# A change to a kernel

A Trainium2 kernel in raw Bass. Each change is traced through the code before it is run; then its result is given, and at the end why.

## The inputs

From the reference program:

~~~python
kernel_name = 'mk_flamingo_gated_d1_seqx_r4_f1c723'
~~~

The reference program's inputs, by name, type and shape:

~~~text
x: float32 [4, 512, 512]
ctx_1024: float32 [4, 512, 256]
g_xattn: float32 [1]
g_ffn: float32 [1]
L0_xattn_Wq: float32 [128, 256]
L0_xattn_bq: float32 [128]
L0_xattn_Wk: float32 [128, 256]
L0_xattn_bk: float32 [128]
L0_ffn_gate_w: float32 [64, 512]
L0_ffn_w_gate: float32 [64, 512, 352]
L0_ffn_w_up: float32 [64, 512, 352]
L0_ffn_w_down: float32 [64, 352, 512]
L0_ffn_sh_gate: float32 [704, 512]
L0_ffn_sh_up: float32 [704, 512]
L0_ffn_sh_down: float32 [512, 704]
~~~

## The kernel

This version passes the check below. Parts that the changes do not touch are left out, as marked.

~~~python
import concourse.bass as bass
from concourse import mybir
from contextlib import ExitStack
P = 128
B, L, H, C, D = 4, 512, 512, 256, 128
T = B * L
E, F, TOPK, CAP = 64, 352, 6, 128
NT = T // P
NTB = L // P
FSH = 2 * F
ROW = H + E
GU = 4 * F
WALL = 2 * GU + 3 * H
ROWS = T + P
EPS = 1e-5
FP = mybir.dt.float32
FR = mybir.dt.float32r
I32 = mybir.dt.int32
ALU = mybir.AluOpType
ACT = mybir.ActivationFunctionType
AX = mybir.AxisListType
BF = mybir.dt.bfloat16
HF = mybir.dt.float16
SLOTS = E * CAP
NOSLOT = 2 * SLOTS
RING = 6
FOUND = -2.0e38
ABSENT = 3.0e38
FKS = [128, 128, F - 256]
EARLY = [0, 4, 8, 12, 13, 14]
LOOPED = 6
LISTS = 2
NXG = 4
NOB = 4
UNITS = {"G": slice(0, GU), "U": slice(GU, 2 * GU), "D": slice(2 * GU, WALL)}
PIECES = {"G": [(P, 0, GU)], "U": [(P, GU, 2 * GU)],
          "D": [(P, 2 * GU, 2 * GU + 2 * H), (FKS[2], 2 * GU + 2 * H, WALL)]}
def plan_jobs():
    jobs = [("s", t, h) for t in EARLY for h in range(2)]
    lead = len(jobs)
    rest = [("s", t, h) for t in range(NT) if t not in EARLY for h in range(2)]
    n = len(rest)
    for e in range(E):
        jobs.append(("e", e, 0))
        if rest and (e + 1) * n // (E - 8) > n - len(rest):
            jobs.append(rest.pop(0))
    assert not rest
    return jobs, lead
class Plan:
    def __init__(self):
        self.jobs, self.lead = plan_jobs()
        jobs = self.jobs
        self.job_of = {j[1]: n for n, j in enumerate(jobs) if j[0] == "e"}
# ... lines 54 to 60 left out
        self.out_no, k = {}, 0
# ... lines 62 to 66 left out
        self._results()
        self.lists_at = self.lead - LISTS
        self._units()
        self._fetches()
    def _results(self):
        late = [n for n in self.out_no if n >= self.lead and self.jobs[n][0] == "s"]
        assert len(late) % 2 == 0
        self.kept = {a: b for a, b in zip(late[0::2], late[1::2])}
        self.pair = {b: a for a, b in self.kept.items()}
        ring = [n for n in self.out_no if n >= LOOPED and n not in self.kept]
        self.ring_no = {n: i for i, n in enumerate(ring)}
        self.before = {b: a for b, a in zip(ring[NOB:], ring)}
        self.before.update({b: a for b, a in zip(late[2::2], late[0::2])})
        self.started, self.added, k = {}, {}, 0
        for n in self.out_no:
            if n in self.kept:
                continue
            self.started[n] = k
            k += 2 if n in self.pair else 1
            self.added[n] = k
            if n in self.pair:
                self.added[self.pair[n]] = k
        assert k == self.outs
    def place(self, n):
        kind, k, _ = self.jobs[n]
        if n < self.lead:
            return (0, 1, 2)[k - (NT - NTB)] if k >= NT - NTB else None
        return k % 2 if kind == "e" else 2
    def x_no(self, n):
        return EARLY.index(self.jobs[n][1]) + 1 if n < self.lead else len(EARLY) + self.src_no[n] + 1
    def _units(self):
        up_, down_ = [(e, u) for e in range(E) for u in ("G", "U")], [(e, "D") for e in range(E)]
        def may(unit, n, behind):
            e, u = unit
            if e < 2:
                return n >= LOOPED if e == 0 else n > self.lists_at
            return self.job_of[e - 2] + (1 if u == "D" else -behind) <= n - 1
        def due(unit):
            return self.job_of[unit[0]] + (unit[1] == "D")
# ... lines 106 to 135 left out
    def turns(self, n):
        s = self.src_no[n + 1] if self.lead <= n + 1 < len(self.jobs) else None
        return s if s is not None and self.first_use[s] == n + 1 else None
    def wset(self, n):
        j = self.jobs[n]
        return j[2] if j[0] == "s" else 2 + j[1]
def build(nc, x, xtr, ctxt, gx, gf, wq, bq, wk, bk, gw, wg, wu, wd, sg, su, sd, cst, y, rows):
    ctx = ExitStack()
    plan = Plan()
    jobs, NJ = plan.jobs, len(plan.jobs)
    def sb(stack, name, shape, dt=FP):
        return stack.enter_context(nc.sbuf_tensor(name, shape, dt))
    def sem(name):
        return ctx.enter_context(nc.semaphore(name))
    ident = sb(ctx, "ident", [P, P])[:, :]
    SWH = [sb(ctx, f"SWH{s}", [P, WALL], FR) for s in range(2)]
    SWL = [sb(ctx, f"SWL{s}", [P, WALL], FR) for s in range(2)]
    with ExitStack() as split:
        RA = [sb(split, f"RA{s}", [P, WALL]) for s in range(2)]
    with ExitStack() as early:
        xrh = sb(early, "xrh", [P, 512], FR)
        xrl = sb(early, "xrl", [P, 512], FR)
        l2T = [sb(early, f"l2T{i}", [P, 512]) for i in range(2)]
        sge = sb(early, "sge", [P, F])
        hge = sb(early, "hge", [P, 384])
        hEh = sb(early, "hEh", [P, 384], FR)
        hEl = sb(early, "hEl", [P, 384], FR)
        obe = sb(early, "obe", [P, H])
    RW = [sb(ctx, f"RW{s}", [P, WALL]) for s in range(2)]
    idx = sb(ctx, "idx", [P, E], I32)
    wc = sb(ctx, "wc", [P, NXG])
    tg2 = sb(ctx, "tg2", [P, 4])
    tgx, tgf = tg2[:, 2:3], tg2[:, 3:4]
    PS = [ctx.enter_context(nc.psum_tensor(f"PS{i}", [P, 512], FP)) for i in range(8)]
    actx = ExitStack()
    xs0 = sb(actx, "xs0", [P, NTB, H])
    cx1 = sb(actx, "cx1", [P, 2, L])
    wqs = sb(actx, "wqs", [P, 2, D])
    wks = sb(actx, "wks", [P, 2, D])
    QT = sb(actx, "QT", [P, L])
    KT = sb(actx, "KT", [P, L])
# ... lines 177 to 184 left out
    r2 = sb(actx, "r2", [P, RING, ROW])
# ... lines 186 to 191 left out
    spare, tok1 = cs[:, 2 * P + E:2 * P + E + 1], cs[:, 2 * P + E + 1:]
# ... lines 193 to 207 left out
    key = sb(actx, "key", [P, 3, E])
    li = sb(actx, "li", [P, 2, E])
    acc_of = lambda tile: li[:, tile % 2, :]
    xt = sb(actx, "xt", [P, 4, L])
    actx.close()
    WH, WL = [None, None], [None, None]
    XG = [sb(ctx, f"XG{i}", [P, ROW]) for i in range(NXG)]
# ... lines 215 to 225 left out
    def mixed(b, i):
        return (i,) if b < B - 1 else ((0, 1), (2,), (3,), ())[i]
    def mix_bank(b, i):
        return 4 if i % 2 == 0 or 0 < b < B - 1 else 6 if b == 0 else 2
    def energy_bank(b, m):
        return 2 if b else (2, 4, 6, 7)[m]
    def turn_order(b):
        return (0, 1, 2, 3) if b < 2 else (2, 0, 1, 3)
    def turn_no(b, m):
        return 4 * b + turn_order(b).index(m) + 1
    def turn_bank(b, m):
        return (0, 1, 2, 4)[m]
    f32 = lambda ap: ap.bitcast(FP)
    def dest(w):
        return (SWH[w], SWL[w]) if w < 2 else (WH[w % 2], WL[w % 2])
    def raw_of(w):
        return RA[w] if w < 2 else RW[1 - w % 2]
    def x_of(n):
        if n < LOOPED:
            return xrh, xrl
        return xTh[plan.place(n)], xTl[plan.place(n)]
    def x_of_tile(tile):
        if tile >= NT - NTB:
            return XG[tile - (NT - NTB)][:, 0:512]
        return l2T[tile % 2][:, :]
    def split_of_tile(tile):
        if tile >= NT - NTB:
            return xTh[tile - (NT - NTB)], xTl[tile - (NT - NTB)]
        return xrh, xrl
    def h_of(n):
        return (sge, hge, hEh, hEl) if n < LOOPED else (sgl, hg, hTh, hTl)
    def out_of(n):
        if n < LOOPED:
            return obe
        return kept if n in plan.kept else ob[plan.ring_no[n] % NOB]
    def banks_of(n):
        return (5, 3) if n < LOOPED else (2 + 2 * (n % 2), 3 + 2 * (n % 2))
    in_x = [sem(f"in_x{i}") for i in range(2)]
    in_ctx = [sem(f"in_ctx{i}") for i in range(2)]
    in_xt = sem("in_xt")
    in_w, in_cst, in_g, in_gw = (sem(f"in_{n}") for n in ("w", "cst", "g", "gw"))
    raw = {(u, i): sem(f"raw{u}{i}") for u in "GUD" for i in range(2)}
    out_z = sem("out_z")
    out_x = [sem(f"out_x{i}") for i in range(2)]
    out_row = [sem(f"out_row{i}") for i in range(RING)]
    xg = [sem(f"xg{i}") for i in range(NXG)]
    xh = [sem(f"xh{i}") for i in range(NXG)]
    acc = sem("acc")
    pe_pj, pe_en, pe_ta, pe_xm, pe_t2, pe_lg, pe_ps, pe_li, pe_tg, pe_gu, pe_th, pe_dn = (
        sem(f"pe_{n}") for n in ("pj", "en", "ta", "xm", "t2", "lg", "ps", "li", "tg", "gu", "th", "dn"))
    (act_tg, act_lT, act_qk, act_ex, act_at, act_AT, act_xc, act_n2, act_l2, act_lg, act_oe, act_sc, act_wh, act_xT, act_si,
     act_hT, act_wc, act_ob) = (sem(f"act_{n}") for n in ("tg", "lT", "qk", "ex", "at", "AT", "xc", "n2", "l2", "lg", "oe", "sc",
                                                  "wh", "xT", "si", "hT", "wc", "ob"))
    (dve_z, dve_c, dve_st1, dve_st2, dve_mv1, dve_mv2, dve_rs, dve_mx, dve_rc, dve_AT, dve_x2, dve_v8, dve_nm,
     dve_mr, dve_mk, dve_pk, dve_key, dve_k8, dve_di, dve_ci, dve_ex, dve_oc, dve_list, dve_rr, dve_ix, dve_sw, dve_wl, dve_xT, dve_hg, dve_hT,
     dve_pad, dve_gt) = (sem(f"dve_{n}") for n in (
         "z", "c", "st1", "st2", "mv1", "mv2", "rs", "mx", "rc", "AT", "x2", "v8", "nm", "mr", "mk", "pk",
         "key", "k8", "di", "ci", "ex", "oc", "list", "rr", "ix", "sw", "wl", "xT", "hg", "hT", "pad", "gt"))
# ... lines 284 to 287 left out
    def raw_in(w, u):
        return (32 if u == "D" else 16) * (w // 2 + 1)
    def high_no(w, u):
        return 3 * w + "GUD".index(u) + 1 if w < 2 else 7 + plan.unit_no[w - 2, u]
    def low_dve(w, u):
        return plan.unit_no[w - 2, u] + 1
    low_dve_early = {(0, "U"): 1, (1, "G"): 2, (1, "U"): 3}
    low_pool_early = {(0, "G"): 1, (0, "D"): 2, (1, "D"): 3}
    def low_pool(w, u):
        return low_pool_early[w, u]
    def wait_low(g, w, u):
        if (w, u) in low_dve_early:
            g.wait_ge(dve_sw, low_dve_early[w, u])
        elif w >= 2:
            g.wait_ge(dve_wl, low_dve(w, u))
        if (w, u) in low_pool_early:
            g.wait_ge(pool_wl, low_pool(w, u))
    def wait_first(g, b):
        if b < 2:
            g.wait_ge(pool_rs1, 9 * (b + 1))
        else:
            g.wait_ge(pool_rsb, 9 * (b - 1))
    def wait_second(g, b):
        if b == 0:
            g.wait_ge(pool_rs2, 8)
        elif b < B - 1:
            g.wait_ge(pool_rsb, 9 * b)
        else:
            g.wait_ge(dve_rs, 13)
    def wait_row(g, tile):
        g.wait_ge(out_row[tile % RING], 16 * (tile // RING + 1))
    def wait_fetched(g, s):
        kind = plan.srcs[s][0]
        count = sum(plan.srcs[r][0] == kind for r in range(s % NXG, s + 1, NXG))
        g.wait_ge((xg if kind == "e" else xh)[s % NXG], 16 * count)
    def wait_x(g, tile):
        g.wait_ge(act_l2, tile + 1)
        if tile in EARLY:
            g.wait_ge(dve_xT, EARLY.index(tile) + 1)
    def wait_turned(g, s):
        g.wait_ge(pe_tg, s + 1)
        g.wait_ge(act_xT, len(EARLY) + s + 1)
    def over_raw(g, w):
        g.wait_ge(act_wh, 3 * w + 3)
        g.wait_ge(dve_sw, 2 * w + 1)
        g.wait_ge(pool_wl, w + 2)
    def over_early(g):
        g.wait_ge(pe_lg, NT - NTB)
        g.wait_ge(pe_dn, LOOPED)
        g.wait_ge(acc, 16 * (LOOPED // 2))
    def over_small(g):
        g.wait_ge(pe_ta, 4 * B)
        g.wait_ge(pe_en, 4 * B)
        g.wait_ge(pe_pj, 2 * B)
        g.wait_ge(out_z, 32)
    def over_x(g):
        g.wait_ge(act_n2, 4 * (B - 1))
        g.wait_ge(out_x[0], 32)
    def over_first(g):
        g.wait_ge(pe_xm, 4 * B)
        g.wait_ge(act_n2, 4 * B)
        g.wait_ge(out_x[1], 32)
    def over_second(g):
        g.wait_ge(pe_lg, NT)
        g.wait_ge(pe_ps, NT)
        g.wait_ge(pool_sc, NT)
        for i in range(RING):
            wait_row(g, NT - 1 - i)
        g.wait_ge(in_gw, 16)
        g.wait_ge(in_cst, 32)
        g.wait_ge(pe_li, NT)
        g.wait_ge(pool_lT, 4 * B)
        g.wait_ge(dve_ix, 2)
    def sync(sp):
        def load_x(b):
            if b >= 2:
                sp.wait_ge(act_n2, 4 * (b - 1))
                sp.wait_ge(out_x[b % 2], 16)
            sp.dma_start(xs[b % 2][:, :, :], x[b].rearrange("(i p) n -> p i n", p=P)).then_inc(in_x[b % 2], 16)
        def load_xt(b):
            if b:
                sp.wait_ge(pool_lT, 4 * b)
            sp.dma_start(xt[:, :, :], xtr[b].rearrange("(c p) l -> p c l", p=P)).then_inc(in_xt, 16)
        def load_ctx(b):
            if b >= 2:
                sp.wait_ge(pe_pj, 2 * (b - 1))
            sp.dma_start(cxs[b % 2][:, :, :], ctxt[b].rearrange("(k p) n -> p k n", p=P)).then_inc(in_ctx[b % 2], 16)
        def load_raw(w, u):
            t = raw_of(w)
            if w >= 4:
                wait_low(sp, w - 2, u)
            elif w >= 2 and u == "G":
                if w == 2:
                    over_raw(sp, 1)
                else:
                    over_early(sp)
            if w < 2:
                cols = slice(w * F, (w + 1) * F)
                g_, u_, d_ = sg[:, cols], su[:, cols], sd[w * F:(w + 1) * F, :]
            else:
                g_, u_, d_ = wg[w - 2], wu[w - 2], wd[w - 2]
            s = raw[u, w % 2]
            if u in "GU":
                src = (g_ if u == "G" else u_).rearrange("(p k) f -> p k f", k=4)
                sp.dma_start(t[:, UNITS[u]].rearrange("p (k f) -> p k f", k=4), src).then_inc(s, 16)
            else:
                o = 2 * GU
                sp.dma_start(t[:, o:o + 2 * H], d_[0:256, :].rearrange("(p k) n -> p (k n)", k=2)).then_inc(s, 16)
                sp.dma_start(t[0:FKS[2], o + 2 * H:o + 3 * H], d_[256:F, :]).then_inc(s, 16)
        def store_x(b):
            sp.wait_ge(dve_x2, 4 * b + 4)
            sp.dma_start(y[b * L:(b + 1) * L, :].rearrange("(i p) n -> p i n", p=P),
                         xs[b % 2][:, :, :]).then_inc(out_x[b % 2], 16)
        def store_row(tile):
            sp.wait_ge(pool_sc, tile + 1)
            sp.dma_start(rows[tile * P:(tile + 1) * P, :], r2[:, tile % RING, :]).then_inc(out_row[tile % RING], 16)
        load_ctx(0)
        sp.dma_start(wqs[:, :, :], wq.rearrange("(k p) d -> p k d", p=P)).then_inc(in_w, 16)
        sp.dma_start(wks[:, :, :], wk.rearrange("(k p) d -> p k d", p=P)).then_inc(in_w, 16)
        sp.dma_start(bqk[:, 0:1], bq).then_inc(in_w, 16)
        sp.dma_start(bqk[:, 1:2], bk).then_inc(in_w, 16)
        load_xt(0)
        load_ctx(1)
        load_x(0)
        load_raw(0, "G")
        load_x(1)
        sp.wait_ge(dve_z, 1)
        sp.dma_start(y[T:ROWS, :], r2[:, RING - 1, 0:H]).then_inc(out_z, 16)
        sp.dma_start(rows[T:ROWS, :], r2[:, RING - 1, :]).then_inc(out_z, 16)
        for w, u in ((0, "U"), (0, "D")):
            load_raw(w, u)
        load_xt(1)
        for w, u in ((1, "G"), (1, "U"), (1, "D")):
            load_raw(w, u)
        for b in range(B):
            if b + 2 < B:
                load_ctx(b + 2)
            if b >= 2:
# ... lines 426 to 448 left out
    def tensor(pe):
        def project(b, k):
            if k == 0:
                pe.wait_ge(in_ctx[b % 2], 16 * (b // 2 + 1))
                pe.wait_ge(in_w, 64)
            if b == 3:
                pe.wait_ge(dve_hg, 2)
            elif b:
                pe.wait_ge(act_qk, 2 * (b - 1) + k + 1)
            w = (wqs, wks)[k]
            for c in range(2):
                t = pe.matmul(PS[(5, 3)[k]][:, :], w[:, c, :], cxs[b % 2][:, c, :], start=(c == 0), stop=(c == 1))
            t.then_inc(pe_pj, 1)
        def energy(b, m):
            pe.wait_ge(act_qk, 2 * b + 2)
            if b:
                pe.wait_ge(act_ex, 4 * b + m)
            pe.matmul(PS[energy_bank(b, m)][:, :], QT[:, m * P:(m + 1) * P], KT[:, :], start=True, stop=True).then_inc(pe_en, 1)
        def transpose_at(b, m):
            pe.wait_ge(act_at, 4 * b + m + 1)
            if m == 0 and b >= 2:
                wait_x(pe, 4 * (b - 1) - 1)
            elif m == 2 and b:
                pe.wait_ge(act_ex, 4 * b + 4)
            elif m == 3 and b:
                pe.wait_ge(dve_x2, 4 * b)
            for c in range(4):
                t = pe.transpose(PS[turn_bank(b, m)][:, c * P:(c + 1) * P], At[:, m, c * P:(c + 1) * P], ident)
            t.then_inc(pe_ta, 1)
# ... lines 478 to 501 left out
        def route_transpose(b, i):
            tile = 4 * b + i
            pe.wait_ge(act_n2, tile + 1)
            if tile:
                wait_x(pe, tile - 1)
            for c in range(4):
                t = pe.transpose(PS[0][:, c * P:(c + 1) * P], r2[:, tile % RING, c * P:(c + 1) * P], ident)
            t.then_inc(pe_t2, 1)
        def route_logits(b, i):
            tile = 4 * b + i
            pe.wait_ge(act_l2, tile + 1)
            if tile:
                pe.wait_ge(dve_key, tile)
            else:
                pe.wait_ge(in_gw, 16)
            if tile >= 2:
                pe.wait_ge(dve_list, tile - 1)
            for c in range(4):
                t = pe.matmul(logits, x_of_tile(tile)[:, c * P:(c + 1) * P], gws[:, c, :], start=(c == 0), stop=(c == 3))
            t.then_inc(pe_lg, 1)
        def route_slots(b, i):
            tile = 4 * b + i
            j = tile % 2
            pe.wait_ge(dve_mk, tile + 1)
            if tile:
                pe.wait_ge(pool_run, tile)
            else:
                pe.wait_ge(dve_c, 3)
            pe.matmul(places, tri[:, :], mk[:, j, :], start=True, stop=False)
            pe.matmul(places, ones[:, :], run[:, tile % 4, :], start=False, stop=True).then_inc(pe_ps, 1)
        def enlist(b, i, read):
            tile = 4 * b + i
            pe.wait_ge(dve_oc, tile + 1)
            pe.wait_ge(act_oe, tile + 1)
            pe.wait_ge(act_lg, read)
            if tile:
                pe.wait_ge(dve_list, tile)
            for k in range(TOPK):
                t = pe.matmul(lists, oc[:, k, :], oe[:, k, :], start=(k == 0), stop=(k == TOPK - 1))
            t.then_inc(pe_li, 1)
        def x_transposes(s):
            wait_fetched(pe, s)
            pe.wait_ge(dve_xT, len(EARLY) + s)
            if s == 0:
                wait_x(pe, NT - 1)
            for c in range(4):
                t = pe.transpose(PS[0][:, c * P:(c + 1) * P], XG[s % NXG][:, c * P:(c + 1) * P], ident)
            t.then_inc(pe_tg, 1)
# ... lines 550 to 597 left out
        def h_transposes(n):
            hg_ = h_of(n)[1]
            pe.wait_ge(dve_hg, n + 1)
            if n == 0 or n == LOOPED:
                pe.wait_ge(dve_pad, 1 + n // LOOPED)
            pairs = hg_[:, 0:2 * P].rearrange("p (m k) -> p k m", k=2)
            for c in range(3):
                t = pe.transpose(PS[1][:, c * P:(c + 1) * P], pairs[:, c, :] if c < 2 else hg_[:, 2 * P:3 * P], ident)
            t.then_inc(pe_th, 1)
        def down(n):
            w = plan.wset(n)
            wh, wl = dest(w)
            _, _, hh, hl = h_of(n)
            bank = plan.dbank[n]
            pe.wait_ge(dve_hT, n + 1)
            if w >= 2 or n < 2:
                wait_low(pe, w, "D")
            if plan.first[n]:
                before = [m for m in range(n) if plan.final[m] and plan.dbank[m] == bank]
                if before:
                    pe.wait_ge(act_ob, plan.out_no[before[-1]] + 1)
                elif bank == 7:
                    pe.wait_ge(dve_ix, 2)
            k = 0
            for c in range(3):
                m = FKS[c]
                o = 2 * GU + c * H
                for a, w_ in ((hh, wh), (hh, wl), (hl, wh)):
                    k += 1
                    t = pe.matmul(PS[bank][:, :], a[0:m, c * P:(c + 1) * P], w_[0:m, o:o + H],
                                  start=(k == 1 and plan.first[n]), stop=(k == 9 and plan.final[n]))
            t.then_inc(pe_dn, 1)
        project(0, 0)
        project(0, 1)
        for m in range(NTB):
            energy(0, m)
        transpose_at(0, 0)
        project(1, 0)
        transpose_at(0, 1)
        project(1, 1)
        transpose_at(0, 2)
        transpose_at(0, 3)
# ... lines 640 to 684 left out
        for n in range(LOOPED, NJ + 1):
# ... lines 686 to 696 left out
                enlist(b, 0, 4 * b + 2)
                route_slots(b, 1)
            elif i <= 3:
                enlist(b, i - 1, 4 * b + i + 1)
                route_slots(b, i)
            elif i == 4:
                enlist(b, 3, NT)
            if n == plan.lead - 1:
                x_transposes(plan.turns(n))
            if i >= 2:
                down(n - 1)
            if n < NJ:
                h_transposes(n)
            if 0 < i < 3:
                route_logits(b, i + 1)
    def scalar(act):
        def lT_high(b, i):
            if i == 0:
                act.wait_ge(in_xt, 16 * (b + 1))
            if b:
                act.wait_ge(pe_xm, 4 * (b - 1) + i + 1)
            cols = slice(i * P, (i + 1) * P)
            act.activation(lTh[:, :, cols], xt[:, :, cols], ACT.Copy).then_inc(act_lT, 1)
        def project(b, k):
            act.wait_ge(pe_pj, 2 * b + k + 1)
            if b == 0:
                act.wait_ge(in_w, 64)
            else:
                act.wait_ge(pe_en, 4 * b)
            act.activation((QT, KT)[k][:, :], PS[(5, 3)[k]][:, :], ACT.Identity, bias=bqk[:, k:k + 1]).then_inc(act_qk, 1)
        def exponent(b, m):
            act.wait_ge(pe_en, 4 * b + m + 1)
            act.wait_ge(dve_mx, 4 * b + m + 1)
            if b:
                act.wait_ge(pe_ta, 4 * b)
            act.activation(At[:, m, :], PS[energy_bank(b, m)][:, :], ACT.Exp, bias=sm[:, 0, m:m + 1],
                           accum_out=sm[:, 1, m:m + 1]).then_inc(act_ex, 1)
        def normalise(b, m):
            act.wait_ge(dve_rc, 4 * b + m + 1)
            act.activation(At[:, m, :], At[:, m, :], ACT.Copy, scale=sm[:, 2, m:m + 1]).then_inc(act_at, 1)
        def at_high(b, m):
            act.wait_ge(pe_ta, turn_no(b, m))
            if b:
                act.wait_ge(pe_xm, 4 * b)
            src = PS[turn_bank(b, m)][:, :].rearrange("p (c m) -> p c m", c=4)
            act.activation(ATh[:, :, m * P:(m + 1) * P], src, ACT.Copy).then_inc(act_AT, 1)
        def less_mean(b, i):
            xb = xs[b % 2]
            wait_first(act, b)
            act.activation(xb[:, i, :], xb[:, i, :], ACT.Identity, bias=rs[:, b % 2, 4, i:i + 1]).then_inc(act_xc, 1)
        def layer2(b, tiles):
            wait_second(act, b)
            act.wait_ge(dve_st2, 4 * b + 4)
            for i in tiles:
                tile = 4 * b + i
                if tile == RING - 1:
                    act.wait_ge(out_z, 32)
                if tile >= RING:
                    wait_row(act, tile - RING)
                    act.wait_ge(pe_t2, tile - RING + 1)
                act.activation(r2[:, tile % RING, 0:H].rearrange("p (k m) -> p k m", k=4),
                               xs[b % 2][:, i, :].rearrange("p (m k) -> p k m", k=4), ACT.Identity,
                               bias=rs[:, 2, 4, i:i + 1], scale=rs[:, 2, 1, i:i + 1]).then_inc(act_n2, 1)
        def x_high(b, i):
            tile = 4 * b + i
            act.wait_ge(pe_t2, tile + 1)
# ... lines 763 to 767 left out
            elif 2 <= tile < NT - NTB:
                act.wait_ge(pe_lg, tile - 1)
            act.activation(x_of_tile(tile), PS[0][:, :], ACT.Copy).then_inc(act_l2, 1)
            if tile in EARLY:
                if 0 < tile < NT - NTB:
                    act.wait_ge(pe_gu, tile // 2)
                act.activation(split_of_tile(tile)[0][:, :], PS[0][:, :], ACT.Copy).then_inc(act_xT, 1)
        def route_copy(b, i):
            tile = 4 * b + i
            act.wait_ge(pe_lg, tile + 1)
            if tile >= RING:
                wait_row(act, tile - RING)
            act.activation(r2[:, tile % RING, H:ROW], logits, ACT.Copy).then_inc(act_lg, 1)
        def number(b, i):
            tile = 4 * b + i
            act.wait_ge(dve_ex, tile + 1)
            if tile:
                act.wait_ge(pe_li, tile)
            else:
                act.wait_ge(pe_pj, 6)
            act.activation(oe[:, :, :], ex[:, :, :], ACT.Copy, scale=tok1[:, tile:tile + 1]).then_inc(act_oe, 1)
        def score(b, i):
            tile = 4 * b + i
            sc = r2[:, tile % RING, H:ROW]
            act.wait_ge(dve_mr, tile + 1)
            act.wait_ge(dve_nm, 2 * tile + 2)
            act.activation(sc, sc, ACT.Exp, bias=rt[:, i, 0:1], accum_out=rt[:, i, 1:2]).then_inc(act_sc, 1)
        def split_high(w, u):
            h, _ = dest(w)
            act.wait_ge(raw[u, w % 2], raw_in(w, u))
            if w == 2:
                over_first(act)
            elif w == 3:
                over_second(act)
            for np_, a, b_ in PIECES[u]:
                t = act.activation(h[0:np_, a:b_], raw_of(w)[0:np_, a:b_], ACT.Copy)
            t.then_inc(act_wh, 1)
        def fetch(s):
            if plan.srcs[s][0] == "e":
                return
            k = plan.srcs[s][1]
            if s >= NXG:
                wait_turned(act, s - NXG)
            else:
                over_small(act)
                over_x(act)
            wait_row(act, k)
            act.dma_start(XG[s % NXG][:, :], rows[k * P:(k + 1) * P, :]).then_inc(xh[s % NXG], 16)
        def source_high(s):
            act.wait_ge(pe_tg, s + 1)
            kind, k, _ = plan.srcs[s]
            if kind == "e":
                act.activation(wc[:, s % NXG:s % NXG + 1], XG[s % NXG][:, H + k:H + k + 1], ACT.Copy).then_inc(act_wc, 1)
            act.activation(x_of(plan.first_use[s])[0][:, :], PS[0][:, :], ACT.Copy).then_inc(act_xT, 1)
        def silu(n):
            act.wait_ge(pe_gu, n + 1)
            if n:
                act.wait_ge(dve_hg, n)
            g = PS[banks_of(n)[0]][:, 0:F]
            if n < plan.lead:
                act.activation(h_of(n)[0][:, :], g, ACT.Tanh, scale=0.5).then_inc(act_si, 1)
            else:
                act.activation(h_of(n)[0][:, :], g, ACT.Silu).then_inc(act_si, 1)
        def h_high(n):
            act.wait_ge(pe_th, n + 1)
            act.activation(h_of(n)[2][:, :], PS[1][:, 0:384], ACT.Copy).then_inc(act_hT, 1)
# ... lines 834 to 1014 left out
    def vector(dve):
        def bn(w, b, i):
            t = dve.bn_stats(st[:, w, i, :], xs[b % 2][:, i, :])
            t.then_inc((dve_st1, dve_st2)[w], 1)
        def aggregate(w, b):
            dve.wait_ge((dve_st1, dve_st2)[w], 4 * b + 4)
            for i in range(NTB):
                t = dve.bn_aggr(mv[:, w, i, :], st[:, w, i, :])
            t.then_inc((dve_mv1, dve_mv2)[w], 1)
        def stats1(b, tiles):
            dve.wait_ge(in_x[b % 2], 16 * (b // 2 + 1))
            if b:
                dve.wait_ge(dve_mv1, b)
                wait_first(dve, b - 1)
            for i in tiles:
                bn(0, b, i)
# ... lines 1031 to 1054 left out
        def maximum(b, m):
            dve.wait_ge(pe_en, 4 * b + m + 1)
            dve.tensor_reduce(sm[:, 0, m:m + 1], PS[energy_bank(b, m)][:, :], AX.X, ALU.max, negate=True).then_inc(dve_mx, 1)
        def inverse(b, m):
            dve.wait_ge(act_ex, 4 * b + m + 1)
            dve.reciprocal(sm[:, 2, m:m + 1], sm[:, 1, m:m + 1]).then_inc(dve_rc, 1)
        def at_low(b, m):
            dve.wait_ge(act_AT, turn_no(b, m))
            src = PS[turn_bank(b, m)][:, :].rearrange("p (c m) -> p c m", c=4)
            dve.tensor_tensor(ATl[:, :, m * P:(m + 1) * P], src, f32(ATh[:, :, m * P:(m + 1) * P]),
                              ALU.subtract).then_inc(dve_AT, 1)
        def residual(b, i):
            xb = xs[b % 2]
            dve.wait_ge(pe_xm, 4 * b + i + 1)
            dve.wait_ge(act_xc, 4 * b + i + 1)
            dve.scalar_tensor_tensor(out=xb[:, i, :], in0=PS[mix_bank(b, i)][:, :], scalar=rs[:, b % 2, 1, i:i + 1], in1=xb[:, i, :],
                                     op0=ALU.mult, op1=ALU.add).then_inc(dve_x2, 1)
        def stats2(b, i):
            dve.wait_ge(dve_x2, 4 * b + i + 1)
            if b:
                dve.wait_ge(dve_mv2, b)
            bn(1, b, i)
# ... lines 1077 to 1089 left out
        def route_mark(b, i):
            tile = 4 * b + i
            j = tile % 2
            dve.wait_ge(dve_nm, 2 * tile + 2)
            if tile >= 2:
                dve.wait_ge(dve_mk, tile - 1)
            dve.match_replace(mr[:, j, :], v8[:, j, :], r2[:, tile % RING, H:ROW], FOUND).then_inc(dve_mr, 1)
            dve.wait_ge(dve_mr, tile + 1)
            if tile >= 2:
                dve.wait_ge(pool_run, tile - 1)
                dve.wait_ge(pe_ps, tile - 1)
            dve.tensor_scalar(mk[:, j, :], mr[:, j, :], FOUND, None, ALU.is_equal).then_inc(dve_mk, 1)
        def route_slots(b, i):
            tile = 4 * b + i
# ... lines 1104 to 1110 left out
            dve.scalar_tensor_tensor(out=key[:, 0, :], in0=ps, scalar=CAP - 0.5, in1=mk[:, j, :], op0=ALU.is_lt,
                                     op1=ALU.mult).then_inc(dve_pk, 1)
            dve.tensor_tensor(key[:, 1, :], base, ps, ALU.subtract).then_inc(dve_key, 1)
            dve.wait_ge(dve_pk, 2 * tile + 1)
            dve.wait_ge(dve_key, tile + 1)
            dve.tensor_tensor(key[:, 2, :], key[:, 0, :], key[:, 1, :], ALU.mult).then_inc(dve_pk, 1)
            dve.wait_ge(dve_pk, 2 * tile + 2)
            dve.max(k8[:, :], key[:, 2, :]).then_inc(dve_k8, 1)
        def route_hot(b, i):
            tile = 4 * b + i
            dve.wait_ge(dve_k8, tile + 1)
            dve.tensor_scalar(di[:, :], k8[:, 0:TOPK], -1.0, float(NOSLOT), ALU.mult, ALU.add).then_inc(dve_di, 1)
            if tile:
                dve.wait_ge(act_oe, tile)
            dve.tensor_tensor(ex[:, :, :], key[:, 2, :].unsqueeze(1).to_broadcast([P, TOPK, E]),
                              k8[:, 0:TOPK].unsqueeze(2).to_broadcast([P, TOPK, E]), ALU.is_equal).then_inc(dve_ex, 1)
            dve.wait_ge(dve_di, tile + 1)
            dve.tensor_scalar(ci[:, :], di[:, :], NOSLOT | (CAP - 1), None, ALU.bitwise_and).then_inc(dve_ci, 1)
            dve.wait_ge(dve_ci, tile + 1)
            if tile:
                dve.wait_ge(pe_li, tile)
            else:
                dve.wait_ge(pe_pj, 6)
            dve.tensor_tensor(oc[:, :, :], column.unsqueeze(1).to_broadcast([P, TOPK, P]),
                              ci[:, :].unsqueeze(2).to_broadcast([P, TOPK, P]), ALU.is_equal).then_inc(dve_oc, 1)
        def make_lists():
            dve.wait_ge(dve_list, NT)
            dve.tensor_scalar(key[:, 0, :], acc_of(NT - 1), 0.5, spare, ALU.is_lt, ALU.mult).then_inc(dve_ix, 1)
            dve.wait_ge(dve_ix, 1)
            dve.scalar_tensor_tensor(out=idx[:, :], in0=acc_of(NT - 1), scalar=-1.0, in1=key[:, 0, :], op0=ALU.add,
                                     op1=ALU.add).then_inc(dve_ix, 1)
        def add_list(b, i):
            tile = 4 * b + i
            if tile == NT - 1:
                dve.wait_ge(pe_li, tile + 1)
            else:
                dve.wait_ge(pe_ps, tile + 2)
            if tile:
                dve.wait_ge(dve_list, tile)
                dve.tensor_tensor(acc_of(tile), acc_of(tile - 1), lists, ALU.add).then_inc(dve_list, 1)
            else:
                dve.tensor_copy(acc_of(tile), lists).then_inc(dve_list, 1)
        def inverse_sum(b, i):
            tile = 4 * b + i
            dve.wait_ge(act_sc, tile + 1)
            if tile >= 4:
                dve.wait_ge(pool_sc, tile - 3)
            dve.reciprocal(rt[:, i, 2:3], rt[:, i, 1:2]).then_inc(dve_rr, 1)
        def split_low(w, u):
            h, l = dest(w)
            dve.wait_ge(act_wh, high_no(w, u))
            if w == 2:
                over_first(dve)
            elif w == 3:
                over_second(dve)
            for np_, a, b_ in PIECES[u]:
                t = dve.tensor_tensor(l[0:np_, a:b_], raw_of(w)[0:np_, a:b_], f32(h[0:np_, a:b_]), ALU.subtract)
            t.then_inc(dve_sw if w < 2 else dve_wl, 1)
        def x_low(b, i):
            tile = 4 * b + i
            if tile not in EARLY:
                return
            h, l = split_of_tile(tile)
            dve.wait_ge(act_xT, EARLY.index(tile) + 1)
            dve.tensor_tensor(l[:, :], PS[0][:, :], f32(h[:, :]), ALU.subtract).then_inc(dve_xT, 1)
        def source_low(s):
            h, l = x_of(plan.first_use[s])
            dve.wait_ge(act_xT, len(EARLY) + s + 1)
            dve.tensor_tensor(l[:, :], PS[0][:, :], f32(h[:, :]), ALU.subtract).then_inc(dve_xT, 1)
        def gate(n):
            s_, hg_, _, _ = h_of(n)
            bg, bu = banks_of(n)
            dve.wait_ge(act_si, n + 1)
            if n < plan.lead:
                dve.scalar_tensor_tensor(out=s_[:, :], in0=s_[:, :], scalar=1.0, in1=PS[bg][:, 0:F], op0=ALU.add,
                                         op1=ALU.mult).then_inc(dve_gt, 1)
                dve.wait_ge(dve_gt, n + 1)
                dve.scalar_tensor_tensor(out=hg_[:, 0:F], in0=s_[:, :], scalar=0.5, in1=PS[bu][:, 0:F], op0=ALU.mult,
                                         op1=ALU.mult).then_inc(dve_hg, 1)
            else:
                dve.tensor_tensor(hg_[:, 0:F], PS[bu][:, 0:F], s_[:, :], ALU.mult).then_inc(dve_hg, 1)
        def h_low(n):
            _, _, hh, hl = h_of(n)
            dve.wait_ge(act_hT, n + 1)
            dve.tensor_tensor(hl[:, :], PS[1][:, 0:384], f32(hh[:, :]), ALU.subtract).then_inc(dve_hT, 1)
# ... lines 1196 to 1292 left out
        over_small(dve)
        dve.memset(hg[:, F:384], 0.0).then_inc(dve_pad, 1)
        route_top(b - 1, 3)
        route_mark(b - 1, 3)
        for n in range(LOOPED, NJ + 1):
            todo = plan.todo[n]
            i = n - LOOPED
            if n >= plan.lead:
                h_low(n - 1)
            if n >= plan.lead - 1:
                for e, u in todo[0][:1]:
                    split_low(2 + e, u)
            if n >= plan.lead and plan.turns(n) is not None:
                source_low(plan.turns(n))
            if i == 0:
                add_list(b - 1, 2)
                route_slots(b - 1, 3)
            elif i == 1:
                add_list(b - 1, 3)
# ... lines 1312 to 1340 left out
                inverse_sum(b, i)
                if i < 3:
                    route_top(b, i + 1)
                    route_mark(b, i + 1)
            if 0 < i and n < plan.lead - 1:
                for e, u in todo[0][:1]:
                    split_low(2 + e, u)
            for e, u in todo[0][1:] + todo[1]:
                split_low(2 + e, u)
    def gpsimd(pool):
        def rstd1(b):
            ve, r, t = (rs[:, b % 2, k, :] for k in range(3))
            at = 9 * b
            pool.wait_ge(dve_mv1, b + 1)
            pool.wait_ge(pool_nh, 3)
            pool.tensor_scalar(ve, mv[:, 0, :, 1], EPS, None, ALU.add).then_inc(pool_rs1, 1)
            pool.wait_ge(pool_rs1, at + 1)
            pool.tensor_tensor(r, ve, rs[:, b % 2, 3, :], ALU.pow).then_inc(pool_rs1, 1)
            pool.wait_ge(pool_rs1, at + 2)
            pool.tensor_tensor(t, r, r, ALU.mult).then_inc(pool_rs1, 1)
            pool.wait_ge(pool_rs1, at + 3)
            pool.tensor_tensor(t, t, ve, ALU.mult).then_inc(pool_rs1, 1)
            pool.wait_ge(pool_rs1, at + 4)
            pool.tensor_scalar(t, t, -0.5, 1.5, ALU.mult, ALU.add).then_inc(pool_rs1, 1)
            pool.wait_ge(pool_rs1, at + 5)
            pool.tensor_tensor(r, r, t, ALU.mult).then_inc(pool_rs1, 1)
            pool.wait_ge(pool_rs1, at + 6)
            pool.wait_ge(act_tg, 1)
            pool.tensor_scalar(r, r, tgx, None, ALU.mult).then_inc(pool_rs1, 1)
            pool.wait_ge(pool_rs1, at + 7)
            pool.tensor_tensor(t, mv[:, 0, :, 0], r, ALU.mult).then_inc(pool_rs1, 1)
            pool.wait_ge(pool_rs1, at + 8)
            pool.tensor_scalar(rs[:, b % 2, 4, :], t, -1.0, None, ALU.mult).then_inc(pool_rs1, 1)
        def rstd_both(b):
            w = (b + 1) % 2
# ... lines 1376 to 1380 left out
            pool.wait_ge(act_n2, 4 * b)
            pool.tensor_scalar(ve, mv[:, :, :, 1], EPS, None, ALU.add).then_inc(pool_rsb, 1)
            pool.wait_ge(pool_rsb, at + 1)
            pool.tensor_tensor(r, ve, half, ALU.pow).then_inc(pool_rsb, 1)
            pool.wait_ge(pool_rsb, at + 2)
            pool.tensor_tensor(t, r, r, ALU.mult).then_inc(pool_rsb, 1)
            pool.wait_ge(pool_rsb, at + 3)
            pool.tensor_tensor(t, t, ve, ALU.mult).then_inc(pool_rsb, 1)
            pool.wait_ge(pool_rsb, at + 4)
# ... lines 1390 to 1418 left out
        def count(b, i):
            tile = 4 * b + i
            pool.wait_ge(dve_mk, tile + 1)
            if tile >= 3:
                pool.wait_ge(pe_ps, tile - 2)
            if tile:
                pool.wait_ge(pool_run, tile)
            else:
                pool.wait_ge(dve_c, 3)
            pool.tensor_tensor(run[:, (tile + 1) % 4, :], run[:, tile % 4, :], mk[:, tile % 2, :],
                               ALU.add).then_inc(pool_run, 1)
        def scale_score(b, i):
            tile = 4 * b + i
            sc = r2[:, tile % RING, H:ROW]
            pool.wait_ge(dve_rr, tile + 1)
            pool.tensor_scalar(sc, sc, rt[:, i, 2:3], tgf, ALU.mult, ALU.mult).then_inc(pool_sc, 1)
        def lT_low(b, i):
            pool.wait_ge(act_lT, 4 * b + i + 1)
            cols = slice(i * P, (i + 1) * P)
            pool.tensor_tensor(lTl[:, :, cols], xt[:, :, cols], f32(lTh[:, :, cols]), ALU.subtract).then_inc(pool_lT, 1)
        def split_low(w, u):
            h, l = dest(w)
            pool.wait_ge(act_wh, high_no(w, u))
            for np_, a, b_ in PIECES[u]:
                t = pool.tensor_tensor(l[0:np_, a:b_], raw_of(w)[0:np_, a:b_], f32(h[0:np_, a:b_]), ALU.subtract)
            t.then_inc(pool_wl, 1)
        def fetch(s):
# ... lines 1446 to 1450 left out
            if e == 0:
# ... lines 1452 to 1454 left out
                for i in range(RING):
                    wait_row(pool, NT - 1 - i)
            pool.indirect_dma_start(out=XG[s % NXG][:, :], out_offset=None, in_=rows[:, :],
                                    in_offset=bass.IndirectOffsetOnAxis(ap=idx[:, e:e + 1], axis=0)
                                    ).then_inc(xg[s % NXG], 16)
        def accumulate(n):
            if n not in plan.started:
                return
            k = jobs[n][1]
            pool.wait_ge(act_ob, plan.out_no[n] + 1)
            if plan.started[n]:
                pool.wait_ge(acc, 16 * plan.started[n])
            if jobs[n][0] == "s":
                for m in ([plan.pair[n]] if n in plan.pair else []) + [n]:
                    k = jobs[m][1]
                    bb = k // NTB
                    pool.wait_ge(out_x[bb % 2], 16 * (bb // 2 + 1))
                    pool.dma_start(y[k * P:(k + 1) * P, :], out_of(m)[:, :], accum_op=ALU.add).then_inc(acc, 16)
            else:
                if k == 0:
                    pool.wait_ge(out_x[0], 32)
                    pool.wait_ge(out_x[1], 32)
                    pool.wait_ge(out_z, 32)
                pool.indirect_dma_start(out=y[:, :], out_offset=bass.IndirectOffsetOnAxis(ap=idx[:, k:k + 1], axis=0),
                                        in_=out_of(n)[:, :], in_offset=None, compute_op=ALU.add).then_inc(acc, 16)
        for w in range(3):
            pool.memset(rs[:, w, 3, :], -0.5).then_inc(pool_nh, 1)
        lT_low(0, 0)
        lT_low(0, 1)
        rstd1(0)
        lT_low(0, 2)
        lT_low(0, 3)
        rstd1(1)
# ... lines 1488 to 1530 left out
        def _(g):
            sync(g)
        @block.scalar
        def _(g):
            scalar(g)
        @block.tensor
        def _(g):
            tensor(g)
        @block.vector
        def _(g):
            vector(g)
        @block.gpsimd
        def _(g):
            gpsimd(g)
    ctx.close()
def kernel(x, ctx_1024, g_xattn, g_ffn, L0_xattn_Wq, L0_xattn_bq, L0_xattn_Wk, L0_xattn_bk, L0_ffn_gate_w,
# ... lines 1547 to 1562 left out
        "gx": c(np.asarray(g_xattn).reshape(1, 1)), "gf": c(np.asarray(g_ffn).reshape(1, 1)),
        "wq": c(np.asarray(L0_xattn_Wq).T), "bq": c(np.asarray(L0_xattn_bq).reshape(D, 1)),
        "wk": c(np.asarray(L0_xattn_Wk).T), "bk": c(np.asarray(L0_xattn_bk).reshape(D, 1)),
        "gw": c(np.asarray(L0_ffn_gate_w).T), "wg": c(L0_ffn_w_gate), "wu": c(L0_ffn_w_up), "wd": c(L0_ffn_w_down),
        "sg": c(np.asarray(L0_ffn_sh_gate).T), "su": c(np.asarray(L0_ffn_sh_up).T),
        "sd": c(np.asarray(L0_ffn_sh_down).T), "cst": cst,
    }
    args = [nc.dram_tensor(f"i_{n}", a.shape, mb.dt.from_np(a.dtype), kind="ExternalInput").ap()
            for n, a in arrays.items()]
    y = nc.dram_tensor("o_y", (ROWS, H), FP, kind="ExternalOutput").ap()
    rows = nc.dram_tensor("rows", (ROWS, ROW), FP, kind="Internal").ap()
    build(nc, *args, y, rows)
    r = run_bass_kernel_spmd(nc, [{f"i_{n}": a for n, a in arrays.items()}], core_ids=[0])
    return r.results[0]["o_y"][0:T].reshape(B, L, H)
~~~

## The check

Each version is built for the chip and then run in the instruction-level simulator with its race detector on. The run must end, and the outputs must be finite and agree with the reference within bounds. A version can fail by a data race, a semaphore race, a deadlock, NaN or inf, wrong values, a read of memory that it has not written, or a refusal by the build. The simulator fills memory that was never written with NaN and refuses most reads of bytes that still belong to an earlier tile.

## Change 1, to the kernel above

~~~diff
--- before.py
+++ after.py
@@ -32,6 +32,7 @@
 LISTS = 2
 NXG = 4
 NOB = 4
+JOINED = [(57, 58), (59, 60), (61, 62)]
 UNITS = {"G": slice(0, GU), "U": slice(GU, 2 * GU), "D": slice(2 * GU, WALL)}
 PIECES = {"G": [(P, 0, GU)], "U": [(P, GU, 2 * GU)],
           "D": [(P, 2 * GU, 2 * GU + 2 * H), (FKS[2], 2 * GU + 2 * H, WALL)]}
@@ -73,6 +74,8 @@
         assert len(late) % 2 == 0
         self.kept = {a: b for a, b in zip(late[0::2], late[1::2])}
         self.pair = {b: a for a, b in self.kept.items()}
+        self.joined = {self.job_of[a]: self.job_of[b] for a, b in JOINED}
+        self.joins = {b: a for a, b in self.joined.items()}
         ring = [n for n in self.out_no if n >= LOOPED and n not in self.kept]
         self.ring_no = {n: i for i, n in enumerate(ring)}
         self.before = {b: a for b, a in zip(ring[NOB:], ring)}
@@ -81,9 +84,11 @@
         for n in self.out_no:
             if n in self.kept:
                 continue
-            self.started[n] = k
+            self.started[n] = self.started[self.joins[n]] if n in self.joins else k
             k += 2 if n in self.pair else 1
             self.added[n] = k
+            if n in self.joins:
+                self.added[self.joins[n]] = k
             if n in self.pair:
                 self.added[self.pair[n]] = k
         assert k == self.outs
@@ -148,6 +153,10 @@
     def sem(name):
         return ctx.enter_context(nc.semaphore(name))
     ident = sb(ctx, "ident", [P, P])[:, :]
+    with ExitStack() as late:
+        picked = [sb(late, f"picked{j}", [P, P])[:, :] for j in range(len(JOINED))]
+        common = [sb(late, f"common{j}", [P, P])[:, :] for j in range(len(JOINED))]
+        every = sb(late, "every", [P, P])[:, :]
     SWH = [sb(ctx, f"SWH{s}", [P, WALL], FR) for s in range(2)]
     SWL = [sb(ctx, f"SWL{s}", [P, WALL], FR) for s in range(2)]
     with ExitStack() as split:
@@ -164,6 +173,8 @@
     RW = [sb(ctx, f"RW{s}", [P, WALL]) for s in range(2)]
     idx = sb(ctx, "idx", [P, E], I32)
     wc = sb(ctx, "wc", [P, NXG])
+    joint = sb(ctx, "joint", [P, 8 + len(JOINED)])
+    idj = sb(ctx, "idj", [P, len(JOINED)], I32)
     tg2 = sb(ctx, "tg2", [P, 4])
     tgx, tgf = tg2[:, 2:3], tg2[:, 3:4]
     PS = [ctx.enter_context(nc.psum_tensor(f"PS{i}", [P, 512], FP)) for i in range(8)]
@@ -236,6 +247,13 @@
     def turn_bank(b, m):
         return (0, 1, 2, 4)[m]
     f32 = lambda ap: ap.bitcast(FP)
+    JOIN0 = JOINED[0][0]
+    fid_of = lambda e: joint[:, e - JOIN0:e - JOIN0 + 1]
+    spare2 = joint[:, 7:8]
+    twice = joint[:, 8:8 + len(JOINED)]
+    last_shared = max(n for n, j in enumerate(jobs) if j[0] == "s")
+    join_at = plan.job_of[JOIN0]
+    join_no = {b: j for j, b in enumerate(plan.joins)}
     def dest(w):
         return (SWH[w], SWL[w]) if w < 2 else (WH[w % 2], WL[w % 2])
     def raw_of(w):
@@ -271,6 +289,8 @@
     xg = [sem(f"xg{i}") for i in range(NXG)]
     xh = [sem(f"xh{i}") for i in range(NXG)]
     acc = sem("acc")
+    pe_pk, pe_mg, dve_sp, dve_dg, dve_cm, dve_tw, dve_ij, dve_mg = (
+        sem(n) for n in ("pe_pk", "pe_mg", "dve_sp", "dve_dg", "dve_cm", "dve_tw", "dve_ij", "dve_mg"))
     pe_pj, pe_en, pe_ta, pe_xm, pe_t2, pe_lg, pe_ps, pe_li, pe_tg, pe_gu, pe_th, pe_dn = (
         sem(f"pe_{n}") for n in ("pj", "en", "ta", "xm", "t2", "lg", "ps", "li", "tg", "gu", "th", "dn"))
     (act_tg, act_lT, act_qk, act_ex, act_at, act_AT, act_xc, act_n2, act_l2, act_lg, act_oe, act_sc, act_wh, act_xT, act_si,
@@ -339,7 +359,7 @@
         g.wait_ge(pe_ta, 4 * B)
         g.wait_ge(pe_en, 4 * B)
         g.wait_ge(pe_pj, 2 * B)
-        g.wait_ge(out_z, 32)
+        g.wait_ge(out_z, 48)
     def over_x(g):
         g.wait_ge(act_n2, 4 * (B - 1))
         g.wait_ge(out_x[0], 32)
@@ -413,6 +433,7 @@
         load_x(1)
         sp.wait_ge(dve_z, 1)
         sp.dma_start(y[T:ROWS, :], r2[:, RING - 1, 0:H]).then_inc(out_z, 16)
+        sp.dma_start(y[ROWS:ROWS + P, :], r2[:, RING - 1, 0:H]).then_inc(out_z, 16)
         sp.dma_start(rows[T:ROWS, :], r2[:, RING - 1, :]).then_inc(out_z, 16)
         for w, u in ((0, "U"), (0, "D")):
             load_raw(w, u)
@@ -627,6 +648,19 @@
                     t = pe.matmul(PS[bank][:, :], a[0:m, c * P:(c + 1) * P], w_[0:m, o:o + H],
                                   start=(k == 1 and plan.first[n]), stop=(k == 9 and plan.final[n]))
             t.then_inc(pe_dn, 1)
+        def pick():
+            pe.wait_ge(act_ob, plan.out_no[last_shared] + 1)
+            for j in range(len(JOINED)):
+                pe.wait_ge(dve_dg, j + 2)
+                pe.matmul(PS[7][:, j * P:(j + 1) * P], every, picked[j], start=True, stop=True).then_inc(pe_pk, 1)
+        def join(b):
+            j = join_no[b]
+            a = plan.joins[b]
+            pe.wait_ge(act_ob, plan.out_no[a] + 1)
+            pe.wait_ge(dve_cm, len(JOINED))
+            if j:
+                pe.wait_ge(dve_mg, j)
+            pe.matmul(PS[7][:, :], common[j], out_of(a)[:, :], start=True, stop=True).then_inc(pe_mg, 1)
         project(0, 0)
         project(0, 1)
         for m in range(NTB):
@@ -703,6 +737,10 @@
                 enlist(b, 3, NT)
             if n == plan.lead - 1:
                 x_transposes(plan.turns(n))
+            if n == join_at:
+                pick()
+            if n - 1 in plan.joins:
+                join(n - 1)
             if i >= 2:
                 down(n - 1)
             if n < NJ:
@@ -750,7 +788,7 @@
             for i in tiles:
                 tile = 4 * b + i
                 if tile == RING - 1:
-                    act.wait_ge(out_z, 32)
+                    act.wait_ge(out_z, 48)
                 if tile >= RING:
                     wait_row(act, tile - RING)
                     act.wait_ge(pe_t2, tile - RING + 1)
@@ -1134,11 +1172,37 @@
             dve.tensor_tensor(oc[:, :, :], column.unsqueeze(1).to_broadcast([P, TOPK, P]),
                               ci[:, :].unsqueeze(2).to_broadcast([P, TOPK, P]), ALU.is_equal).then_inc(dve_oc, 1)
         def make_lists():
+            some = slice(JOIN0, JOIN0 + 6)
+            dve.tensor_scalar(spare2, spare, float(P - 1), None, ALU.add).then_inc(dve_sp, 1)
+            dve.wait_ge(dve_sp, 1)
             dve.wait_ge(dve_list, NT)
             dve.tensor_scalar(key[:, 0, :], acc_of(NT - 1), 0.5, spare, ALU.is_lt, ALU.mult).then_inc(dve_ix, 1)
             dve.wait_ge(dve_ix, 1)
+            dve.scalar_tensor_tensor(out=joint[:, 0:6], in0=acc_of(NT - 1)[:, some], scalar=-1.0, in1=key[:, 0, some], op0=ALU.add,
+                                     op1=ALU.add).then_inc(dve_sp, 1)
             dve.scalar_tensor_tensor(out=idx[:, :], in0=acc_of(NT - 1), scalar=-1.0, in1=key[:, 0, :], op0=ALU.add,
                                      op1=ALU.add).then_inc(dve_ix, 1)
+        def spread():
+            dve.wait_ge(pe_dn, last_shared + 1)
+            dve.wait_ge(dve_sp, 2)
+            dve.memset(every, 1.0).then_inc(dve_dg, 1)
+            for j, (_, e) in enumerate(JOINED):
+                dve.tensor_scalar(picked[j], ident, fid_of(e), None, ALU.mult).then_inc(dve_dg, 1)
+        def find_common():
+            for j, (e, _) in enumerate(JOINED):
+                dve.wait_ge(pe_pk, j + 1)
+                dve.tensor_scalar(common[j], PS[7][:, j * P:(j + 1) * P], fid_of(e), None, ALU.is_equal).then_inc(dve_cm, 1)
+            for j in range(len(JOINED)):
+                dve.wait_ge(dve_cm, j + 1)
+                dve.tensor_reduce(twice[:, j:j + 1], common[j], AX.X, ALU.max).then_inc(dve_tw, 1)
+            for j, (e, _) in enumerate(JOINED):
+                dve.wait_ge(dve_tw, j + 1)
+                dve.scalar_tensor_tensor(out=idj[:, j:j + 1], in0=twice[:, j:j + 1], scalar=spare2, in1=fid_of(e),
+                                         op0=ALU.mult, op1=ALU.max).then_inc(dve_ij, 1)
+        def join(b):
+            dve.wait_ge(act_ob, plan.out_no[b] + 1)
+            dve.wait_ge(pe_mg, join_no[b] + 1)
+            dve.tensor_tensor(out_of(b)[:, :], PS[7][:, :], out_of(b)[:, :], ALU.add).then_inc(dve_mg, 1)
         def add_list(b, i):
             tile = 4 * b + i
             if tile == NT - 1:
@@ -1299,6 +1363,8 @@
             i = n - LOOPED
             if n >= plan.lead:
                 h_low(n - 1)
+            if n - 2 in plan.joins:
+                join(n - 2)
             if n >= plan.lead - 1:
                 for e, u in todo[0][:1]:
                     split_low(2 + e, u)
@@ -1347,6 +1413,10 @@
                     split_low(2 + e, u)
             for e, u in todo[0][1:] + todo[1]:
                 split_low(2 + e, u)
+            if n == join_at - 1:
+                spread()
+            if n == join_at:
+                find_common()
     def gpsimd(pool):
         def rstd1(b):
             ve, r, t = (rs[:, b % 2, k, :] for k in range(3))
@@ -1474,8 +1544,15 @@
                 if k == 0:
                     pool.wait_ge(out_x[0], 32)
                     pool.wait_ge(out_x[1], 32)
-                    pool.wait_ge(out_z, 32)
-                pool.indirect_dma_start(out=y[:, :], out_offset=bass.IndirectOffsetOnAxis(ap=idx[:, k:k + 1], axis=0),
+                    pool.wait_ge(out_z, 48)
+                at = idx[:, k:k + 1]
+                if n in plan.joined:
+                    j = join_no[plan.joined[n]]
+                    at = idj[:, j:j + 1]
+                    pool.wait_ge(dve_ij, j + 1)
+                elif n in plan.joins:
+                    pool.wait_ge(dve_mg, join_no[n] + 1)
+                pool.indirect_dma_start(out=y[:, :], out_offset=bass.IndirectOffsetOnAxis(ap=at, axis=0),
                                         in_=out_of(n)[:, :], in_offset=None, compute_op=ALU.add).then_inc(acc, 16)
         for w in range(3):
             pool.memset(rs[:, w, 3, :], -0.5).then_inc(pool_nh, 1)
@@ -1569,7 +1646,7 @@
     }
     args = [nc.dram_tensor(f"i_{n}", a.shape, mb.dt.from_np(a.dtype), kind="ExternalInput").ap()
             for n, a in arrays.items()]
-    y = nc.dram_tensor("o_y", (ROWS, H), FP, kind="ExternalOutput").ap()
+    y = nc.dram_tensor("o_y", (ROWS + P, H), FP, kind="ExternalOutput").ap()
     rows = nc.dram_tensor("rows", (ROWS, ROW), FP, kind="Internal").ap()
     build(nc, *args, y, rows)
     r = run_bass_kernel_spmd(nc, [{f"i_{n}": a for n, a in arrays.items()}], core_ids=[0])
~~~

### Trace

1. Inventory, in diff order.
- `JOINED` names three expert pairs; `joined`/`joins` map their jobs.
- `started[b]` becomes `started[a]`; `added[a]` becomes `added[b]`.
- Stack `late` has `picked`, `common` and `every`, seven [128,128] fp32 tiles at the address that `SWH[0]` then takes.
- `joint` [P,11] and `idj` [P,3] int32 are persistent. There are helper lambdas and eight semaphores.
- `out_z` waits go 32 to 48, with a third zeroing DMA into `y[ROWS:ROWS+P]`; `y` grows by P rows.
- PE gains `pick` and `join` on `PS[7]`.
- DVE gains `joint` and `spare2` in `make_lists`, then `spread`, `find_common` and `join`.
- Pool scatters a by `idj`, and b after `dve_mg`.

2. Index arithmetic. An empty list entry gives `-1 + spare`, and the dummy rows start at T, so `spare` is T+p+1. `spare2` adds 127, giving T+128+p = ROWS+p. That lies inside `ROWS + P` and is zeroed. `joint` columns are 0..5 for experts 57..62, 7 for `spare2` and 8..10 for `twice`: eleven columns, no overlap.

3. Is the merge algebra right? `every.T @ picked[j]` puts fid_b(q) in column q of every partition. `common[p,q]` is fid_b(q) == fid_a(p). As stationary operand it yields out[q] = sum over p of common[p,q]·out_a[p], which is a's row for b's token. The ids stay below 2432, exact in fp32. `idj = max(twice*spare2, fid_a)` sends shared rows of a to ROWS+p. Slots empty in both lists at the same p also match; a then goes to ROWS+p and b to T+p. The destinations of a and b are disjoint.

4. Do the unordered scatters of a and b lose an addition? The Trainium skill's DMA page says concurrent accumulates on the same bytes lose writes. By step 3 no row is shared, and the next scatter waits for `16 * started`, which counts both. No printed wait asks for the value between the two, since `added[a]` equals `added[b]`. The `acc` wait of b repeats a value that Pool already met before a.

5. Job positions. There are 20 late shared jobs. (e+1)*20//56 reaches 20 at e=55, so the last shared job follows expert 55, then 56, 57 and so on run contiguously. `join_at` is `last_shared + 2`.

6. Region of `SWH[0]`. 7*512 = 3584 bytes lie inside its 17408 bytes. `spread` waits `pe_dn >= last_shared + 1`; PE matmuls complete in order, so every shared weight read is over. The early writers and splitters are behind those same matmuls through `wait_low` and the high-half waits. Experts use `WH`/`WL`. Each late tile is written before its read: `dve_dg` j+2 covers `every` and `picked[j]`, and `dve_cm` 3 covers all of `common`.

7. `make_lists`. `dve_sp` 1 covers `spare2`. The `joint` op reads `key` after `dve_ix` 1. `over_second` waits `dve_ix` 2, whose instruction follows on the same strict-FIFO engine. `spread` waits `dve_sp` 2. `fid_of` and `spare2` are [P,1] fp32 pointers, legal for DVE.

8. Can `spread` deadlock? DVE is at the end of iteration last_shared+1 and waits for down(last_shared), which PE issues in that same iteration and before `h_transposes(n)`. DVE's next iteration opens with `h_low(n)`, which itself needs those transposes. PE therefore cannot need later DVE work before that down. No cycle. `find_common` needs `pick`, which sits before down in iteration `join_at`; its `act_ob` concerns a down of the iteration before.

9. `join`. PE runs join(b) at b+1, DVE at b+2. For b=62 that is n = NJ, which the loop includes. PE waits `dve_mg` j before overwriting `PS[7]`, and `dve_cm` 3 before the first. The output slot of a is reused four outputs later after `added[a]`, now the completion of b, which itself waits for `dve_mg` and so for PE's read. For the 57/58 pair, job 61's output waits for that scatter, produced after DVE iteration 60. The Pool order in `_fetches` and the loop is left out; no printed cycle.

10. `out_z`: three DMAs give 48, and all printed waits are 48. Eight more semaphores leave the printed set below the 256 on the core, of which some are reserved. Space growth is small.

11. Bank 7 during `pick` and `find_common`. PE: three matmuls to `PS[7][:, j*P:(j+1)*P]`, each `then_inc(pe_pk, 1)`, each waiting for `dve_dg, j + 2` behind one `act_ob` wait. DVE: for j=0 waits `pe_pk >= 1` and reads columns 0:128, while matmul j=1 may be writing columns 128:256. The same holds for the j=1 read against matmul j=2. All touch one 2 KiB bank and all four quadrants. The PSUM page of the Trainium skill calls any TensorE write beside a VectorE read in one bank × quadrant a collision, even at disjoint columns.

12. Does something earlier on DVE order it? `find_common` is last in iteration `join_at`. `gate(n)` there waits for `pe_gu` n+1; that matmul must precede `h_transposes(n)`. No gate/up call is printed after `pick`, so it lies in the left-out head of the loop, before `pick`. `h_low(n-1)` needs transposes of the previous iteration. `split_low` in this iteration waits only for `act_wh`. If ACT drains down(n-1), issued after `pick`, before one of those high splits, the order would follow indirectly, but that loop is left out. No printed line holds matmul 1 or 2 behind the DVE read, or the read behind `pe_pk` 3.

13. The existing code shows the contrast: `add_list` waits `pe_ps, tile + 2`, a later PE write rather than only the one producing `lists`. `pick` has no such counterpart.

14. Who else uses bank 7? `pick` waits for the last shared output; whether an expert's `dbank` is 7 is in left-out `__init__` lines. No finding there.

15. Weighing. The algebra, indices, slot reuse and `acc` counts close. The open place is step 11, a possible PSUM bank conflict between PE's second and third pick matmuls and DVE's comparisons, closed by no printed line but perhaps by an unseen ACT order. The concurrent scatters come second, closed by row disjointness. The forecast is a reported race on bank 7, with real doubt.

Verdict before the run: it fails with a data race (chance of passing: 45 in 100).

### Result

The version failed with a data race.

~~~text
PsumBankConflict: PSUM bank conflict (core 0): DVE READ(PS7) and the earlier PE WRITE(PS7) both use PSUM bank 7, partitions 0-31, and nothing orders them: the earlier instruction is PE instruction #4042 and engine DVE is only synchronized with PE instructions through #4040.
Prior Instruction I-7629 :  PE Matmult wait:S[dve_dg]>=4 out=[dt.float32@PS7_set+256:[[512, 128], [1, 128]]] in=[dt.float32@picked2_set:[[128, 128], [1, 128]], dt.float32@every_set:[[128, 128], [1, 128]]] start_tensor_calc=True stop_tensor_calc=True tile_size=(128, 128) tile_position=(0, 0)  update:S[pe_pk]++1
Current Instruction I-9869 : DVE TensorScalarPtr wait:S[pe_pk]>=1 out=[dt.float32@common0_set:[[128, 128], [1, 128]]] in=[dt.float32@PS7_set:[[512, 128], [1, 128]], dt.float32@joint_set:[[11, 128], [1, 1]]] op0=AluOpType.is_equal reverse0=False op1=AluOpType.bypass reverse1=False apply_transpose=False is_tensor_scalar_addr=False is_scalar_tensor_tensor=False is_tensor_tensor_scan=False negate_second_output=False  update:S[dve_cm]++1
~~~

## Trying a fix

Step 11 found it. The write is PE #4042, the third pick matmul, columns 256:384 of `PS7`; the read is I-9869, comparison 0, whose `pe_pk` >= 1 covers PE only through #4040. Every comparison must wait for all three picks before touching bank 7.

~~~diff
--- before.py
+++ after.py
@@ -1191,5 +1191,5 @@
         def find_common():
             for j, (e, _) in enumerate(JOINED):
-                dve.wait_ge(pe_pk, j + 1)
+                dve.wait_ge(pe_pk, len(JOINED))
                 dve.tensor_scalar(common[j], PS[7][:, j * P:(j + 1) * P], fid_of(e), None, ALU.is_equal).then_inc(dve_cm, 1)
             for j in range(len(JOINED)):
~~~

A count of 3 on `pe_pk` puts every pick write before the first comparison. The picks need only `act_ob` and `dve_dg`, both raised without `find_common`, so no cycle appears. Later writes to bank 7 by `join` already wait for `dve_cm` 3 or `dve_mg`. What remains is a fault this one hid: an unprinted use of bank 7, the Pool order in the left-out loop, or the paired scatters. That risk is modest. Chance of passing: 84 in 100.

The patched version passed the check.

The run confirms that the wait for 3 orders the three pick writes before the comparisons, and that no other fault shows in the simulator; the patched version was not run on a chip. The patch cures the fault and gives up only the overlap of the first two comparisons with later picks, which was the conflict itself. The forecast's unprinted bank 7 uses and Pool order rested on left-out lines.

## Why change 1 failed

The deciding rule is that two engines may not access one PSUM bank and 32-partition quadrant unordered, even at disjoint columns; the Trainium skill's PSUM page states it. Nothing had to protect these lines before the change, since `pick` and `find_common` came with it.

A chip could be harmed too, if the accesses overlap in time: the PSUM page says such overlap raises `PSUM_COLLISION`, and colliding reads mostly return wrong data, which could corrupt `common`.

The trace in hindsight. Step 11 decided it: the bank, both engines, the wait of 1 and the later matmuls hold. Recounted were the 20 late shared jobs, `last_shared + 2`, 3584 and 17408 bytes, the 48 of `out_z`, and `spare2`.

Step 12 says that `gate(n)` waits for `pe_gu` n+1, but the printed `gate` waits for `act_si`, which `silu` raises after its own wait for `pe_gu`; the order it draws from this stands. Step 12 left open whether unseen ACT work orders the pair. The message settles that for the third matmul, which DVE's synchronization did not reach. Steps 9, 12 and 14 touched left-out lines in the Pool order, the loop head and `dbank`. The patched version's pass shows no fault there in the simulator, but settles nothing for a chip. The concurrent scatters of step 4 also stand in the patched version, and row disjointness closes them.

To carry over. When a change puts several matmul results in columns of one PSUM bank and another engine reads them, check that each matmul that writes a bank and quadrant being read is ordered either before the read or after it, not only the one that produced the columns read. Here the simplest order was to let the first read wait for the last pick.
